# Semaphore waits ahead of the indirect store of expert results in the GpSimd expert loop

A Trainium2 kernel in raw Bass, reviewed for correctness before it was run.

## The reference

~~~python
import numpy as np
import jax
import jax.numpy as jnp
def _softmax(x, axis=-1):
    return jax.nn.softmax(x, axis=axis)
def _gelu(x):
    return jax.nn.gelu(x, approximate=True)
def _silu(x):
    return jax.nn.silu(x)
def _sigmoid(x):
    return jax.nn.sigmoid(x)
def _layernorm(x, axis=-1, eps=1e-05):
    m = jnp.mean(x, axis=axis, keepdims=True)
    v = jnp.var(x, axis=axis, keepdims=True)
    return (x - m) / jnp.sqrt(v + eps)
def _scatter_add(tgt, idx, src, axis=0):
    return tgt.at[idx].add(src)
def _segment_sum(src, seg, n):
    return jax.ops.segment_sum(src, seg, n)
kernel_name = 'mk_seq_preln_d1_jaxref_r8_80a1b8'
def setup_inputs(seed: int=0):
    np.random.seed(seed)
    _w = jnp.asarray
    def _L0_attn_setup():
        import jax, jax.numpy as jnp
        import numpy as np
        HEAD_NUM = 16
        key = jax.random.key(seed)
        ks = jax.random.split(key, 9)
        B, S, D = (4, 256, 128)
        def xavier(k, shape):
            limit = jnp.sqrt(6.0 / (shape[0] + shape[1]))
            return jax.random.uniform(k, shape, jnp.float32, -limit, limit)
        return {'x': jax.random.normal(ks[0], (B, S, D), jnp.float32), 'Wq': xavier(ks[1], (D, D)), 'bq': jnp.zeros((D,), jnp.float32), 'Wk': xavier(ks[2], (D, D)), 'bk': jnp.zeros((D,), jnp.float32), 'Wv': xavier(ks[3], (D, D)), 'bv': jnp.zeros((D,), jnp.float32), 'Wo': xavier(ks[4], (D, D)), 'bo': jnp.zeros((D,), jnp.float32)}
    _L0_attn_in = _L0_attn_setup()
    def _L0_ffn_setup():
        import jax, jax.numpy as jnp
        import numpy as np
        B, S, D, F, E = (2, 256, 128, 512, 8)
        LN_EPS = 1e-05
        def _layer_norm(x, gamma, beta):
            mu = jnp.mean(x, axis=-1, keepdims=True)
            var = jnp.mean(jnp.square(x - mu), axis=-1, keepdims=True)
            return (x - mu) * jax.lax.rsqrt(var + LN_EPS) * gamma + beta
        key = jax.random.key(seed)
        ks = jax.random.split(key, 8)
        def xavier(k, shape):
            fan_in, fan_out = (shape[-1], shape[-2])
            a = jnp.sqrt(6.0 / (fan_in + fan_out))
            return jax.random.uniform(k, shape, jnp.float32, -a, a)
        return {'tgt': jax.random.normal(ks[0], (B, S, D), jnp.float32), 'Wr': xavier(ks[1], (E, D)), 'br': jnp.zeros((E,), jnp.float32), 'W1': xavier(ks[2], (E, F, D)), 'b1': jnp.zeros((E, F), jnp.float32), 'W2': xavier(ks[3], (E, D, F)), 'b2': jnp.zeros((E, D), jnp.float32), 'gamma': jnp.ones((D,), jnp.float32), 'beta': jnp.zeros((D,), jnp.float32)}
    _L0_ffn_in = _L0_ffn_setup()
    _d = {'L0_attn_x': _L0_attn_in['x'], 'L0_attn_Wq': _L0_attn_in['Wq'], 'L0_attn_bq': _L0_attn_in['bq'], 'L0_attn_Wk': _L0_attn_in['Wk'], 'L0_attn_bk': _L0_attn_in['bk'], 'L0_attn_Wv': _L0_attn_in['Wv'], 'L0_attn_bv': _L0_attn_in['bv'], 'L0_attn_Wo': _L0_attn_in['Wo'], 'L0_attn_bo': _L0_attn_in['bo'], 'L0_ffn_Wr': _L0_ffn_in['Wr'], 'L0_ffn_br': _L0_ffn_in['br'], 'L0_ffn_W1': _L0_ffn_in['W1'], 'L0_ffn_b1': _L0_ffn_in['b1'], 'L0_ffn_W2': _L0_ffn_in['W2'], 'L0_ffn_b2': _L0_ffn_in['b2'], 'L0_ffn_gamma': _L0_ffn_in['gamma'], 'L0_ffn_beta': _L0_ffn_in['beta']}
    _x0 = _d['L0_attn_x']
    _d['L0_attn_x'] = jax.random.normal(jax.random.fold_in(jax.random.key(seed), 1), (8, 512, 128), dtype=_x0.dtype)
    del _x0
    return _d
def reference(L0_attn_x, L0_attn_Wq, L0_attn_bq, L0_attn_Wk, L0_attn_bk, L0_attn_Wv, L0_attn_bv, L0_attn_Wo, L0_attn_bo, L0_ffn_Wr, L0_ffn_br, L0_ffn_W1, L0_ffn_b1, L0_ffn_W2, L0_ffn_b2, L0_ffn_gamma, L0_ffn_beta):
    def _L0_attn_ref(x, Wq, bq, Wk, bk, Wv, bv, Wo, bo):
        import jax, jax.numpy as jnp
        import numpy as np
        HEAD_NUM = 16
        B, S, D = x.shape
        H = HEAD_NUM
        hd = D // H
        def proj(W, b):
            return (x @ W.T + b).reshape(B, S, H, hd).transpose(0, 2, 1, 3)
        Q, K, V = (proj(Wq, bq), proj(Wk, bk), proj(Wv, bv))
        scale = 1.0 / jnp.sqrt(jnp.float32(hd))
        scores = jnp.einsum('bhqd,bhkd->bhqk', Q, K) * scale
        attn = jax.nn.softmax(scores, axis=-1)
        out = jnp.einsum('bhqk,bhkd->bhqd', attn, V)
        out = out.transpose(0, 2, 1, 3).reshape(B, S, D)
        return out @ Wo.T + bo
    def _L0_ffn_ref(tgt, Wr, br, W1, b1, W2, b2, gamma, beta):
        import jax, jax.numpy as jnp
        import numpy as np
        B, S, D, F, E = (2, 256, 128, 512, 8)
        LN_EPS = 1e-05
        def _layer_norm(x, gamma, beta):
            mu = jnp.mean(x, axis=-1, keepdims=True)
            var = jnp.mean(jnp.square(x - mu), axis=-1, keepdims=True)
            return (x - mu) * jax.lax.rsqrt(var + LN_EPS) * gamma + beta
        logits = jnp.einsum('bsd,ed->bse', tgt, Wr) + br
        top_v, top_i = jax.lax.top_k(logits, 2)
        top_w = jax.nn.softmax(top_v, axis=-1)
        n_exp = logits.shape[-1]
        router_w = jnp.sum(jax.nn.one_hot(top_i, n_exp, dtype=top_w.dtype) * top_w[..., None], axis=-2)
        h = jnp.einsum('bsd,efd->bsef', tgt, W1) + b1
        h = jax.nn.relu(h)
        o = jnp.einsum('bsef,edf->bsed', h, W2) + b2
        tgt2 = jnp.einsum('bsed,bse->bsd', o, router_w)
        return _layer_norm(tgt + tgt2, gamma, beta)
    x = L0_attn_x
    x = x + _L0_attn_ref(_layernorm(x, axis=-1), L0_attn_Wq, L0_attn_bq, L0_attn_Wk, L0_attn_bk, L0_attn_Wv, L0_attn_bv, L0_attn_Wo, L0_attn_bo)
    x = x + _L0_ffn_ref(_layernorm(x, axis=-1), L0_ffn_Wr, L0_ffn_br, L0_ffn_W1, L0_ffn_b1, L0_ffn_W2, L0_ffn_b2, L0_ffn_gamma, L0_ffn_beta)
    return x
_drawn_inputs = setup_inputs
def setup_inputs(seed=0):
    import zlib
    import numpy as np
    out = dict(_drawn_inputs(seed))
    spreads = {'L0_attn_bq': (0.0, 0.478),
     'L0_attn_bk': (0.0, 0.8),
     'L0_attn_bv': (0.0, 0.1),
     'L0_attn_bo': (0.0, 0.1),
     'L0_ffn_br': (0.0, 0.1),
     'L0_ffn_b1': (0.0, 0.1),
     'L0_ffn_b2': (0.0, 0.1),
     'L0_ffn_gamma': (1.0, 0.2),
     'L0_ffn_beta': (0.0, 0.1)}
    factors = {}
    for name, (base, spread) in spreads.items():
        noise = np.random.default_rng([zlib.crc32(name.encode()), seed]).standard_normal(out[name].shape)
        drawn = base * np.exp(spread * noise) if base else spread * noise
        out[name] = jnp.asarray(drawn.astype(out[name].dtype))
    for name, factor in factors.items():
        out[name] = (out[name] * factor).astype(out[name].dtype)
    return out
~~~

## The kernel before

This version passed the check below.

Parts that the change does not touch are left out, as marked.

~~~python
from contextlib import ExitStack
import numpy as np
import concourse.bass as bass
from concourse import mybir
ALU = mybir.AluOpType
ACT = mybir.ActivationFunctionType
F32 = mybir.dt.float32
F32R = mybir.dt.float32r
U32 = mybir.dt.uint32
I32 = mybir.dt.int32
AX_X = mybir.AxisListType.X
ds = bass.ds
P = 128
B, S, D = 8, 512, 128
H = 16
HD = D // H
TILES = S // P
QUADS = H // 4
GROUPS = QUADS * TILES
E = 8
F = 512
FC = F // P
N = B * S
HALVES = 2
SLOTS = HALVES * P
REGION = N + SLOTS
GOALS = 4
TAILS = E // HALVES
ROW = D + 4
NOWHERE = 1 << 20
SCALE = float(np.float32(1.0) / np.sqrt(np.float32(HD)))
EPS = 1e-5
SCORE_ROWS = 3 * HD
SHIFT_ROW = SCORE_ROWS
ST_LAG = 5
PV_LAG = 7
FIRST_BEAT = -11
LAST_BEAT = GROUPS * (B - 1) + 46
LOOP_FROM = 37
LOOPS = 5
SIDES = 14
HIGHS = 10
PLACE_STEPS = 1 + TILES + 5
S_BANKS = 3
ST_BANKS = 2
PT_SLOTS = 4
# ... lines 47 to 72 left out
SIDE = {}
# ... lines 74 to 117 left out
def layer(nc, x, Wq, bq, Wk, bk, Wv, bv, Wo, bo, Wr, br, W1, b1, W2, b2, gamma, beta, out):
    sent = nc.dram_tensor("sent", (E * REGION, ROW), F32, kind="Internal").ap()
    results = nc.dram_tensor("results", (2 * N, D), F32, kind="Internal").ap()
    unread = nc.dram_tensor("unread", (HALVES, TILES), F32, kind="Internal").ap()
    with ExitStack() as ctx:
        def sb(name, shape, dt=F32):
            return ctx.enter_context(nc.sbuf_tensor(name, shape, dt))
# ... lines 125 to 146 left out
def attention(nc, x, Wq, bq, Wk, bk, Wv, bv, Wo, bo, Wr, br, W1, b1, W2, beta, kept, sent):
    xres, ident, fill = kept.xres, kept.ident, kept.fill
    with ExitStack() as ctx:
        def sb(name, shape, dt=F32):
            return ctx.enter_context(nc.sbuf_tensor(name, shape, dt))
        def sem(name):
            return ctx.enter_context(nc.semaphore(name))
        def psum(name, banks=1):
            return ctx.enter_context(nc.psum_tensor(name, [P, banks, 512], F32))
# ... lines 156 to 772 left out
                    t.wait(pe, pv_copied, q + 1, QUADS)
                    if isinstance(t.turn, int) and (b := t.every(GROUPS, 42, B)) is not None:
                        t.wait(pe, logits_read, b + 1, 1)
                    if q + 3 <= QUADS * B:
                        t.wait(pe, shift_added, q + 3, QUADS)
                    else:
                        t.wait(pe, o_normed, q, QUADS)
                    for j in range(TILES):
                        ins = nc.tensor.transpose(turn_psum[:, 0, P * j:P * j + P], pvs[:, q % 2, P * j:P * j + P],
                                                  ident[:])
                    ins.then_inc(o_turned, 1)
                if (b := t.every(GROUPS, 39, B)) is not None:
                    t.wait(pe, side_done, SIDE["X2T", b] + 1, SIDES)
                    t.wait(pe, o_normed, min(QUADS * b + 7, QUADS * B), QUADS)
                    if isinstance(t.turn, int) and b > 0:
                        t.wait(pe, counts_read, b, 1)
                    for j in range(TILES):
                        ins = mm(turn_psum[:, 0, E * j:E * j + E], xt2[:, P * j:P * j + P], wrt[:],
                                 start=True, stop=True)
                    ins.then_inc(logits_made, 1)
                if (b := t.every(GROUPS, 43, B)) is not None:
                    t.wait(pe, load_done, b + 1, 1)
                    t.wait(pe, o_normed, min(QUADS * b + 8, QUADS * B), QUADS)
                    flat = load[:].rearrange("p j e -> p (j e)")
                    mm(turn_psum[:, 0, 0:TILES * E], before[:], flat, start=True, stop=True)
                    mm(turn_psum[:, 0, TILES * E:2 * TILES * E], ones_sq[:], flat, start=True, stop=True)\
                        .then_inc(counts_made, 1)
            def side(t):
                if not side_task(t.T):
                    return
                kind, of = side_task(t.T)
                i = SIDE[kind, of]
                t.wait(pe, side_done, i, SIDES)
                c = of % QUADS
                if kind == "XT":
                    t.wait(pe, xn_done, of + 1, 1)
                    for j in range(TILES):
                        ins = nc.tensor.transpose(side_psum[:, 0, P * j:P * j + P], xn[:, j, :], ident[:])
                elif kind in ("K", "Q"):
                    w = 0 if kind == "K" else 1
                    ins = split3(side_psum[:, 0, :], wh[:, w, c, :], wl[:, w, c, :], xth[:], xtl[:])
                elif kind == "X2T":
                    t.wait(pe, xn2_done, of + 1, 1)
                    for j in range(TILES):
                        ins = nc.tensor.transpose(side_psum[:, 0, P * j:P * j + P], xrow[:, 0, j, 0:D], ident[:])
                elif kind == "V":
                    for j in range(TILES):
                        cols = slice(64 * (of % 2), 64 * (of % 2) + 64)
                        ins = split3(side_psum[:, 0, 64 * j:64 * j + 64], xth[:, P * j:P * j + P],
                                     xtl[:, P * j:P * j + P], wvh[:, cols], wvl[:, cols])
                elif kind == "OT":
                    t.wait(pe, o_normed, QUADS * (of + 1), QUADS)
                    for j in range(TILES):
                        ins = nc.tensor.transpose(side_psum[:, 0, P * j:P * j + P], onorm[:, j, :], ident[:])
                else:
                    for j in range(TILES):
                        ins = split3(side_psum[:, 0, P * j:P * j + P], oth[:, P * j:P * j + P],
                                     otl[:, P * j:P * j + P], woh[:], wol[:])
                ins.then_inc(side_made, 1)
            def values(t):
                n = t.pv()
                if n is None:
                    return
                q = n // 4
                t.wait(pe, exp_done, 4 * n + 4, 4 * GROUPS)
                if n % 4 == 0:
                    t.wait(pe, side_done, SIDE["V", q // 2] + 1, SIDES)
                    if q > 0:
                        t.wait(pe, pv_copied, q, QUADS)
                for g in range(4):
                    ins = mm(pv_psum[32 * g:32 * g + 32, 0, :], vst[:, n % 4, 4 * (q % QUADS) + g, :],
                             pt[:, n % PT_SLOTS, g, :], start=(n % 4 == 0), stop=(n % 4 == 3))
                ins.then_inc(pv_made, 1)
            def beat(t):
                scores(t, 0)
                scores_t(t, 0)
                scores(t, 1)
                scores_t(t, 1)
                scores(t, 2)
                turn(t)
                side(t)
                scores_t(t, 2)
                scores(t, 3)
                scores_t(t, 3)
                values(t)
                for n in expert_weights(t):
                    if n % E == 0:
                        pe.wait_ge((w1_loaded, w2_loaded)[n // E], 16)
                    if n >= 2:
                        pe.wait_ge(high, n - 1)
                        pe.wait_ge(low, min(n - 1, E))
                    for c in range(FC):
                        src = w1raw[:, FC * n + c, :] if n < E else w2raw[:, n - E, P * c:P * c + P]
                        ins = nc.tensor.transpose(weights_bank(n)[:, P * c:P * c + P], src, ident[:])
                    ins.then_inc(turned, 1)
                if t.T == 2:
                    pe.wait_ge(b1_loaded, 16)
                    nc.tensor.transpose(turn_psum[:, 0, 0:E * FC], b1raw, ident[0:E * FC, 0:E * FC])\
                        .then_inc(b1_turned, 1)
            beats(pe, beat)
            kept.count_turns("tensor", pe, table_ready)
def experts(nc, gamma, b2, kept, sent, results, unread, out):
    with ExitStack() as ctx:
        def sb(name, shape, dt=F32):
            return ctx.enter_context(nc.sbuf_tensor(name, shape, dt))
        def sem(name):
            return ctx.enter_context(nc.semaphore(name))
        def psum(name, banks=1):
            return ctx.enter_context(nc.psum_tensor(name, [P, banks, 512], F32))
        ident, w1h, w1l, w2t, b1c = kept.ident, kept.w1h, kept.w1l, kept.w2t, kept.b1c
        gammab, b2b = sb("gammab", [P, D]), sb("b2b", [P, E, D])
        eps2, power2 = sb("eps2", [P, TILES]), sb("power2", [P, TILES])
        lot = sb("lot", [P, HALVES, ROW])
        goals = sb("goals", [P, GOALS, HALVES, 2], U32)
        ysum = sb("ysum", [P, HALVES, D])
        xh, xl = sb("xh", [P, SLOTS], F32R), sb("xl", [P, SLOTS], F32R)
        hid = sb("hid", [P, FC, SLOTS])
        res = sb("res", [P, HALVES, D])
        goal_now = sb("goal_now", [P, HALVES], U32)
        got = sb("got", [P, 2, TILES * B, D])
        z1 = sb("z1", [P, TILES, D])
        z = sb("z", [P, 2, TILES, D])
        stats3 = sb("stats3", [P, 2, TILES, 6])
        moments3 = sb("moments3", [P, 2, TILES, 2])
        vareps3, rstd3 = sb("vareps3", [P, 2, TILES]), sb("rstd3", [P, 2, TILES])
        zero4, minus_mean, shift3 = sb("zero4b", [P, TILES]), sb("minus_mean3", [P, 2, TILES]), sb("shift3", [P, 2, TILES])
        normed = sb("normed", [P, 2, TILES, D])
        scaled = sb("scaled", [P, 2, TILES, D])
        h_psum = psum("h_psum", FC)
        y_psum = psum("y_psum", HALVES)
        x_psum = psum("x_psum")
        const_ready, b2_loaded, y_summed = sem("const_ready"), sem("b2_loaded"), sem("y_summed")
        rows_stored = [sem(f"rows_stored{h}") for h in range(HALVES)]
        lot_loaded, lot_turned, goals_taken = (sem(n) for n in ("lot_loaded", "lot_turned", "goals_taken"))
        xh_done, xl_done, h_made, relu_act, y_made, y_done = (
            sem(n) for n in ("xh_done", "xl_done", "h_made", "relu_act", "y_made", "y_done"))
        got_in = [sem("got_in_even"), sem("got_in_odd")]
        z1_done, z_done, s3_done, m3_done, v3_done, r3_done = (
            sem(n) for n in ("z1_done", "z_done", "s3_done", "m3_done", "v3_done", "r3_done"))
        n_done, g_done, fin_done, stored, shift_done = (
            sem(n) for n in ("n_done", "g_done", "fin_done", "stored", "shift3_done"))
        block = ctx.enter_context(nc.Block())
        def counts_of(name, eng):
            turns = kept.turns[name]
            first = [0]
            for e in range(E):
                first.append(eng.snap(turns[e] + first[e], min_val=e + 1, max_val=LOTS))
            return turns, first
        LOTS = 2 * N // SLOTS + E
        sent_e = sent.rearrange("(e r) c -> e r c", e=E)
        def stored_count(lots):
            return lots * 16 + 16
        @block.sync
        def _(sp):
            turns, first = counts_of("sync", sp)
            def load(v, src):
                sp.wait_ge(lot_turned, v + 1)
                sp.wait_ge(goals_taken, v + 1)
                sp.dma_start(lot[:], src.rearrange("(h p) c -> p h c", p=P)).then_inc(lot_loaded, 16)
            for e in range(E):
                with sp.Fori(0, turns[e]) as i:
                    at = sp.snap(i * SLOTS, min_val=0, max_val=N - SLOTS)
                    v = sp.snap(first[e] + i, min_val=0, max_val=LOTS)
                    load(v, sent_e[e, ds(at, SLOTS), :])
            total = first[E]
            load(total, sent_e[0, 0:SLOTS, :])
            got_from = results.rearrange("(k t p) d -> p k t d", k=2, p=P)
            def fetch(at, parity):
                for k in range(2):
                    sp.dma_start(got[:, k, at, :], got_from[:, k, at, :]).then_inc(got_in[parity], 16)
            for h in range(HALVES):
                sp.wait_ge(rows_stored[h], stored_count(total))
            for b in range(2):
                fetch(slice(b * TILES, b * TILES + TILES), b)
            with sp.Fori(1, B // 2) as pair:
                for parity in range(2):
                    at = sp.snap((pair * 2 + parity) * TILES, min_val=2 * TILES, max_val=(B - 1) * TILES)
                    sp.wait_ge(got_in[parity], pair * 32)
                    fetch(ds(at, TILES), parity)
            out_tiles = out.rearrange("b (j p) d -> p b j d", p=P)
            with sp.Fori(0, B) as b:
                to = sp.snap(b + 0, min_val=0, max_val=B - 1)
                at = sp.snap(b * TILES, min_val=0, max_val=(B - 1) * TILES)
                sp.wait_ge(fin_done, b + 1)
                sp.dma_start(out_tiles[:, ds(to, 1)], got[:, 0:1, ds(at, TILES), :]).then_inc(stored, 16)
            sp.wait_ge(stored, 16 * B)
        @block.gpsimd
        def _(pool):
            nc.gpsimd.memset(eps2[:], EPS)
            nc.gpsimd.memset(power2[:], -0.5)
            nc.gpsimd.memset(zero4[:], 0.0).then_inc(const_ready, 1)
            pool.wait_ge(const_ready, 1)
            for h in range(HALVES):
                pool.dma_start(unread[h:h + 1, :], zero4[0:1, :]).then_inc(rows_stored[h], stored_count(0))
            turns, first = counts_of("gpsimd", pool)
            for e in range(E):
                with pool.Fori(0, turns[e]) as i:
                    u = first[e] + i
                    for h in range(HALVES):
                        pool.wait_ge(y_done, (u * HALVES + h + 1) * 2)
                        nc.gpsimd.indirect_dma_start(
                            out=results, out_offset=bass.IndirectOffsetOnAxis(
                                ap=goal_now[:, h:h + 1], axis=0),
                            in_=res[:, h, :], in_offset=None, bounds_check=2 * N - 1, oob_is_err=False)\
                            .then_inc(rows_stored[h], 16)
            def scale(b, parity):
                pool.wait_ge(m3_done, b + 1)
                nc.gpsimd.tensor_tensor(vareps3[:, parity], moments3[:, parity, :, 1], eps2[:], ALU.add).then_inc(v3_done, 1)
                nc.gpsimd.tensor_tensor(minus_mean[:, parity], zero4[:], moments3[:, parity, :, 0], ALU.subtract)\
                    .then_inc(v3_done, 1)
                pool.wait_ge(v3_done, b * 2 + 2)
                nc.gpsimd.tensor_tensor(rstd3[:, parity], vareps3[:, parity], power2[:], ALU.pow).then_inc(r3_done, 1)
                pool.wait_ge(r3_done, b + 1)
                nc.gpsimd.tensor_tensor(shift3[:, parity], minus_mean[:, parity], rstd3[:, parity], ALU.mult)\
                    .then_inc(shift_done, 1)
            def total_of(b, parity):
                pool.wait_ge(g_done, b + 1)
                at = tiles(b)
                nc.gpsimd.tensor_tensor(got[:, 0, at, :], scaled[:, parity], kept.xres[:, at, :], ALU.add)\
                    .then_inc(fin_done, 1)
            scale(0, 0)
            scale(1, 1)
            with pool.Fori(1, B // 2) as pair:
                for parity in range(2):
                    scale(pair * 2 + parity, parity)
                    total_of(pair * 2 + parity - 2, parity)
            total_of(B - 2, 0)
            total_of(B - 1, 1)
        @block.scalar
        def _(act):
            act.wait_ge(lot_loaded, 16)
            act.dma_start(b2b[:], b2.rearrange("(a e) d -> a e d", a=1).to_broadcast([P, E, D])).then_inc(b2_loaded, 16)
            act.dma_start(gammab[:], gamma.rearrange("(a d) -> a d", a=1).to_broadcast([P, D])).then_inc(b2_loaded, 16)
            turns, first = counts_of("scalar", act)
            def split_high(count):
                act.wait_ge(lot_turned, count)
                nc.scalar.copy(xh[:], x_psum[:, 0, 0:SLOTS]).then_inc(xh_done, 1)
            split_high(2)
            for e in range(E):
                with act.Fori(0, turns[e]) as i:
                    u = first[e] + i
                    for f in range(FC):
                        act.wait_ge(h_made, u * FC + f + 1)
                        nc.scalar.activation(hid[:, f, :], h_psum[:, f, 0:SLOTS], ACT.Relu,
                                             bias=b1c[:, FC * e + f:FC * e + f + 1]).then_inc(relu_act, 1)
                    split_high(u + 3)
            def norm(b, parity):
                act.wait_ge(shift_done, b + 1)
                for j in range(TILES):
                    ins = nc.scalar.activation(normed[:, parity, j, :], z[:, parity, j, :], ACT.Identity,
                                               bias=shift3[:, parity, j:j + 1], scale=rstd3[:, parity, j:j + 1])
                ins.then_inc(n_done, 1)
            with act.Fori(0, B // 2) as pair:
                for parity in range(2):
                    norm(pair * 2 + parity, parity)
        @block.vector
        def _(dve):
            nc.vector.memset(z1[:, 0, 0:1], 0.0).then_inc(y_summed, HALVES)
            nc.vector.memset(z1[:, 0, 1:2], 0.0).then_inc(goals_taken, 1)
            nc.vector.memset(z1[:, 0, 2:3], 0.0).then_inc(lot_turned, 1)
            turns, first = counts_of("vector", dve)
            def split_low(count):
                dve.wait_ge(xh_done, count)
                nc.vector.tensor_tensor(xl[:], x_psum[:, 0, 0:SLOTS], xh[:].bitcast(F32), ALU.subtract)\
                    .then_inc(xl_done, 1)
            def take_goals(v):
                dve.wait_ge(lot_loaded, v * 16 + 16)
                nc.vector.tensor_copy(goals[:, ds(v & (GOALS - 1), 1)],
                                      lot[:, :, D:D + 2].bitcast(U32).unsqueeze(1)).then_inc(goals_taken, 1)
            take_goals(0)
            split_low(1)
            for e in range(E):
                if e == 0:
                    dve.wait_ge(b2_loaded, 16 * 2)
                with dve.Fori(0, turns[e]) as i:
                    u = first[e] + i
                    take_goals(u + 1)
                    split_low(u + 2)
                    for h in range(HALVES):
                        dve.wait_ge(y_made, u * HALVES + h + 1)
                        nc.vector.tensor_tensor(ysum[:, h, :], y_psum[:, h, 0:D], b2b[:, e, :], ALU.add)\
                            .then_inc(y_summed, 1)
                        dve.wait_ge(rows_stored[h], stored_count(u))
                        dve.wait_ge(y_summed, u * HALVES + HALVES + h + 1)
                        nc.vector.tensor_copy(goal_now[:, h:h + 1], goals[:, u & (GOALS - 1), h, 0:1])\
                            .then_inc(y_done, 1)
                        nc.vector.tensor_scalar(res[:, h, :], ysum[:, h, :],
                                                goals[:, u & (GOALS - 1), h, 1:2].bitcast(F32), None,
                                                ALU.mult).then_inc(y_done, 1)
            def scale(b, parity):
                if not isinstance(b, int) or b > 1:
                    dve.wait_ge(fin_done, b - 1)
                dve.wait_ge(n_done, b + 1)
                nc.vector.tensor_tensor(scaled[:, parity], normed[:, parity],
                                        gammab[:].unsqueeze(1).to_broadcast([P, TILES, D]), ALU.mult).then_inc(g_done, 1)
            def combine(b, parity, fetched):
                dve.wait_ge(got_in[parity], fetched * 32)
                at = tiles(b)
                nc.vector.tensor_tensor(z1[:], got[:, 0, at, :], kept.xn2[:, at, :], ALU.add).then_inc(z1_done, 1)
                dve.wait_ge(z1_done, b + 1)
                if not isinstance(b, int) or b > 1:
                    dve.wait_ge(n_done, b - 1)
                nc.vector.tensor_tensor(z[:, parity], z1[:], got[:, 1, at, :], ALU.add).then_inc(z_done, 1)
                dve.wait_ge(z_done, b + 1)
                for j in range(TILES):
                    ins = nc.vector.bn_stats(stats3[:, parity, j, :], z[:, parity, j, :])
                ins.then_inc(s3_done, 1)
                dve.wait_ge(s3_done, b + 1)
                if not isinstance(b, int) or b > 1:
                    scale(b - 2, parity)
                for j in range(TILES):
                    ins = nc.vector.bn_aggr(moments3[:, parity, j, :], stats3[:, parity, j, :])
                ins.then_inc(m3_done, 1)
            combine(0, 0, 1)
            combine(1, 1, 1)
            combine(2, 0, 2)
            combine(3, 1, 2)
            with dve.Fori(2, B // 2) as pair:
                for parity in range(2):
                    combine(pair * 2 + parity, parity, pair + 1)
            scale(B - 2, 0)
            scale(B - 1, 1)
        @block.tensor
        def _(pe):
            mm = nc.tensor.matmul
            turns, first = counts_of("tensor", pe)
            def turn_lot(v):
                pe.wait_ge(lot_loaded, v * 16 + 16)
                for h in range(HALVES):
                    ins = nc.tensor.transpose(x_psum[:, 0, P * h:P * h + P], lot[:, h, 0:D], ident[:])
                ins.then_inc(lot_turned, 1)
            turn_lot(0)
            for e in range(E):
                with pe.Fori(0, turns[e]) as i:
                    u = first[e] + i
                    pe.wait_ge(xh_done, u + 1)
                    pe.wait_ge(xl_done, u + 1)
                    for f in range(FC):
                        k = FC * e + f
                        dst = h_psum[:, f, 0:SLOTS]
                        mm(dst, w1h[:, k, :], xh[:], start=True, stop=False)
                        mm(dst, w1h[:, k, :], xl[:], start=False, stop=False)
                        mm(dst, w1l[:, k, :], xh[:], start=False, stop=True).then_inc(h_made, 1)
                    turn_lot(u + 1)
                    for h in range(HALVES):
                        pe.wait_ge(y_summed, u * HALVES + h + 1)
                        for f in range(FC):
                            if h == 0:
                                pe.wait_ge(relu_act, u * FC + f + 1)
                            ins = mm(y_psum[:, h, 0:D], hid[:, f, P * h:P * h + P], w2t[:, FC * e + f, :],
                                     start=(f == 0), stop=(f == FC - 1))
                        ins.then_inc(y_made, 1)
_INS = ["L0_attn_x", "L0_attn_Wq", "L0_attn_bq", "L0_attn_Wk", "L0_attn_bk", "L0_attn_Wv", "L0_attn_bv",
        "L0_attn_Wo", "L0_attn_bo", "L0_ffn_Wr", "L0_ffn_br", "L0_ffn_W1", "L0_ffn_b1", "L0_ffn_W2",
        "L0_ffn_b2", "L0_ffn_gamma", "L0_ffn_beta"]
def kernel(**inputs):
    import numpy as _np
    import concourse.bacc as _bacc
    from concourse import mybir as _mybir
    from concourse.bass_utils import run_bass_kernel_spmd as _run
    nc = _bacc.Bacc("TRN2", target_bir_lowering=False, num_devices=1)
    arrays, args = {}, []
    for name in _INS:
        a = _np.ascontiguousarray(inputs[name])
        arrays[f"in_{name}_dram"] = a
        args.append(nc.dram_tensor(f"in_{name}_dram", a.shape, _mybir.dt.from_np(a.dtype), kind="ExternalInput").ap())
    args.append(nc.dram_tensor("out_0_dram", (B, S, D), _mybir.dt.float32, kind="ExternalOutput").ap())
    layer(nc, *args)
    r = _run(nc, [arrays], core_ids=[0])
    return r.results[0]["out_0_dram"]
~~~

## The change

The GpSimd queue of `experts` scatters each half lot of weighted expert outputs from `res` to the DRAM tensor `results`, at the row numbers held in `goal_now`. The store follows the Vector engine's `y_done` count. The change states a second precondition at the store: the constants that this queue sets up at its start must be complete, which is expressed by a wait on `const_ready` before each indirect DMA.

~~~diff
--- before.py
+++ after.py
@@ -969,8 +969,9 @@
                 with pool.Fori(0, turns[e]) as i:
                     u = first[e] + i
                     for h in range(HALVES):
                         pool.wait_ge(y_done, (u * HALVES + h + 1) * 2)
+                        pool.wait_ge(const_ready, 1)
                         nc.gpsimd.indirect_dma_start(
                             out=results, out_offset=bass.IndirectOffsetOnAxis(
                                 ap=goal_now[:, h:h + 1], axis=0),
                             in_=res[:, h, :], in_offset=None, bounds_check=2 * N - 1, oob_is_err=False)\
~~~

## The check

The check is the build for the chip, then a run in the instruction-level simulator with its race detector on. The run must end, and the outputs must be finite and agree with the reference within bounds. The ways it can end:

A. it passes
B. a data race: two accesses to the same memory (SBUF, PSUM or DRAM) that nothing orders, a PSUM bank conflict among them
C. a semaphore race: a wait that different increments can meet, or an increment or clear that is not ordered with a wait and can change what the wait sees
D. deadlock or hang: instructions wait on each other for ever, whether the build finds the cycle, the simulator stops, or the run times out
E. NaN or inf turns up in an output or on the way
F. wrong values: finite, but they differ from the reference by more than the check allows
G. a read of memory that was never written or still holds another tile's data, or an access out of bounds
H. the build refuses the kernel: no space, an operand or instruction that the hardware rules do not allow, or a check of the builder such as low-precision accumulation
I. the chip stops the program with an error

## The review, before the run

The diff adds one instruction, `pool.wait_ge(const_ready, 1)`, inside `pool.Fori(0, turns[e])`, once per half. No address, shape, dtype, increment or existing wait changes.

**Can the new wait block?** In the code of `experts`, `const_ready` has one producer: `nc.gpsimd.memset(zero4[:], 0.0).then_inc(const_ready, 1)`. The same queue already executes `pool.wait_ge(const_ready, 1)` before the two `unread` DMAs, ahead of every loop. The count is therefore 1 before the first trip. The wait is `>=` and takes nothing away, and no line of `experts` lowers or clears the semaphore. At most LOTS = 2·4096/256 + 8 = 40 lots run, so at most 80 extra waits run, and each is already met.

**Can it be met by the wrong increment?** Only one increment of 1 exists and the threshold is 1, so the wait is not ambiguous. No DMA increments this semaphore, so partial DMA counts cannot satisfy it.

**Does the old ordering survive?** `pool.wait_ge(y_done, (u * HALVES + h + 1) * 2)` still precedes the DMA on the same queue. If only the nearer wait is attached to the DMA, the `y_done` wait still stops the sequencer first. The kernel already uses this form: `load` on sync has waits on `lot_turned` and `goals_taken` before one `dma_start`, and TensorE waits on `xh_done` and `xl_done` before a matmul.

**Counts of `y_done`.** DVE increments it twice per half, for `goal_now` and then `res`. After half h of lot u the count is 4u + 2h + 2, which equals the waited value. Both operands have landed before the scatter. The maximum is 160.

**Reuse of `goal_now` and `res`.** DVE waits `rows_stored[h] >= stored_count(u)` = 16u + 16 before rewriting either. The `unread` DMA contributes 16, and the u earlier scatters of that half contribute 16 each. All are needed, so the previous scatter of the half is complete.

**Cycle.** Pool waits on DVE's `y_done`, and DVE waits on Pool's earlier `rows_stored`. The new wait depends only on a memset that is already complete, so it adds no edge to that loop. Sync's final wait is `stored_count(total)`, at most 656, and the number of increments is unchanged.

**Fetch after store.** Sync still waits on both `rows_stored` semaphores before reading `results`. The new wait does not move any increment.

**Build.** The threshold is an immediate, so no new register or snap is needed. No SBUF, PSUM or semaphore is allocated. Two consecutive waits before an operation are ordinary in this kernel.

**Bounds and uninitialised reads.** `bounds_check=2 * N - 1` = 8191 with `oob_is_err=False` is unchanged, as are the indices from `goals`.

**PSUM and numerics.** The GpSimd loop does not touch PSUM, and no arithmetic changes. The cost is a little sequencer time per half. Every consumer of the scatter is held by a counted semaphore, so a small delay changes no ordering.

**Least trust.** The adjacent pair of waits before an indirect DMA deserves the least, because the `y_done` threshold comes from a register and may have to stand as its own instruction. Queue order and the existing two-wait DMAs close that suspicion. The wait is redundant, since the store reads neither `zero4`, `eps2` nor `power2`, but it is harmless.

Chances: A 96%, B 1%, C 1%, D 0.5%, E 0.2%, F 0.3%, G 0.2%, H 0.7%, I 0.1%.

Forecast: A.

## The result

The version passed the check.

## An earlier try

An earlier version of this change failed with a data race:

~~~text
RaceCondition: Single-core race (core 0)
WRITE(fence2) without proper synchronization with prior op WRITE(fence2) which is Pool instruction #283, but this WRITE is only synchronized with Pool instructions through #280.
Prior Instruction I-6151 :  PL TensorTensor wait:S[y_done]>=R[Pool_tmp_6148] out=[dt.float32@fence2_set:[[2, 128], [1, 1]]] in=[dt.float32@zero4b_set:[[4, 128], [1, 1]], dt.float32@zero4b_set:[[4, 128], [1, 1]]] op=AluOpType.add 
Current Instruction I-6160 :  PL TensorTensor wait:S[y_done]>=R[Pool_tmp_6157] out=[dt.float32@fence2_set:[[2, 128], [1, 1]]] in=[dt.float32@zero4b_set:[[4, 128], [1, 1]], dt.float32@zero4b_set:[[4, 128], [1, 1]]] op=AluOpType.add 
~~~

From that version to this one:

~~~diff
--- before.py
+++ after.py
@@ -883,19 +883,18 @@
         gammab, b2b = sb("gammab", [P, D]), sb("b2b", [P, E, D])
         eps2, power2 = sb("eps2", [P, TILES]), sb("power2", [P, TILES])
         lot = sb("lot", [P, HALVES, ROW])
         goals = sb("goals", [P, GOALS, HALVES, 2], U32)
         ysum = sb("ysum", [P, HALVES, D])
         xh, xl = sb("xh", [P, SLOTS], F32R), sb("xl", [P, SLOTS], F32R)
         hid = sb("hid", [P, FC, SLOTS])
         res = sb("res", [P, HALVES, D])
         goal_now = sb("goal_now", [P, HALVES], U32)
-        fence2 = sb("fence2", [P, HALVES])
         got = sb("got", [P, 2, TILES * B, D])
         z1 = sb("z1", [P, TILES, D])
         z = sb("z", [P, 2, TILES, D])
         stats3 = sb("stats3", [P, 2, TILES, 6])
         moments3 = sb("moments3", [P, 2, TILES, 2])
         vareps3, rstd3 = sb("vareps3", [P, 2, TILES]), sb("rstd3", [P, 2, TILES])
         zero4, minus_mean, shift3 = sb("zero4b", [P, TILES]), sb("minus_mean3", [P, 2, TILES]), sb("shift3", [P, 2, TILES])
         normed = sb("normed", [P, 2, TILES, D])
         scaled = sb("scaled", [P, 2, TILES, D])
@@ -965,19 +964,19 @@
             pool.wait_ge(const_ready, 1)
             for h in range(HALVES):
                 pool.dma_start(unread[h:h + 1, :], zero4[0:1, :]).then_inc(rows_stored[h], stored_count(0))
             turns, first = counts_of("gpsimd", pool)
             for e in range(E):
                 with pool.Fori(0, turns[e]) as i:
                     u = first[e] + i
                     for h in range(HALVES):
                         pool.wait_ge(y_done, (u * HALVES + h + 1) * 2)
-                        nc.gpsimd.tensor_tensor(fence2[:, 0:1], zero4[:, 0:1], zero4[:, 0:1], ALU.add)
+                        pool.wait_ge(const_ready, 1)
                         nc.gpsimd.indirect_dma_start(
                             out=results, out_offset=bass.IndirectOffsetOnAxis(
                                 ap=goal_now[:, h:h + 1], axis=0),
                             in_=res[:, h, :], in_offset=None, bounds_check=2 * N - 1, oob_is_err=False)\
                             .then_inc(rows_stored[h], 16)
             def scale(b, parity):
                 pool.wait_ge(m3_done, b + 1)
                 nc.gpsimd.tensor_tensor(vareps3[:, parity], moments3[:, parity, :, 1], eps2[:], ALU.add).then_inc(v3_done, 1)
                 nc.gpsimd.tensor_tensor(minus_mean[:, parity], zero4[:], moments3[:, parity, :, 0], ALU.subtract)\
~~~

## Why

The change adds a wait that is already met, so it holds for two reasons. It cannot block, and it removes no ordering that was there before.

**It cannot block.** The only increment of `const_ready` in `experts` is on `nc.gpsimd.memset(zero4[:], 0.0).then_inc(const_ready, 1)`. The same Pool queue already stops at `pool.wait_ge(const_ready, 1)` before the `unread` DMAs, and both stand in code order ahead of every `pool.Fori(0, turns[e])`. Nothing in `experts` lowers the semaphore. At most 40 lots with two halves each give 80 repeats of a test that is already true. A threshold of 2 would have hung Pool at its first scatter, since only one increment exists (not run).

**The real guard stays.** `goal_now` and `res` are written by the Vector engine and read by the scatter. `pool.wait_ge(y_done, (u * HALVES + h + 1) * 2)` still stands before the DMA on the same queue. The Vector engine adds two per half, so after half h of lot u the count is 4u + 2h + 2, which is the threshold. Had `const_ready` replaced this wait, nothing would have ordered the scatter after its two operands (not run).

**Buffer reuse is untouched.** The Vector engine waits for `rows_stored[h]` to reach 16u + 16 before it rewrites either buffer. The initial DMA gives 16, and each of the u earlier scatters of that half gives 16. The diff moves none of these increments, so the final waits of the sync queue still match.

**What the earlier try decides.** It had an instruction in the same position: `nc.gpsimd.tensor_tensor(fence2[:, 0:1], zero4[:, 0:1], zero4[:, 0:1], ALU.add)`. It wrote column 0 for both halves and carried no `then_inc`, so no semaphore in the code counted its completion. The detector reported two Pool writes to `fence2`: the later "is only synchronized with Pool instructions through #280", while the earlier is "#283". Both ran on one engine and both waited on `y_done`. The `y_done` wait orders Pool after the Vector engine; it did not carry far enough back to cover the previous Pool write. That nothing reads `fence2` did not excuse it.

The GPSIMD page of the Trainium skill says that consecutive Pool instructions are no barrier between the Q7 cores. Its measured case is a read of partitions that another core wrote; here both instructions cover the same partitions, so each core rewrites its own, and the page does not show that this pair goes wrong on the chip. The detector asks for an order all the same.

The present version keeps the position and drops the write. A semaphore wait has no output, so no pair of `fence2` accesses is left to order.

**What the evidence does not settle.** In the earlier try the tool prints "wait:S[y_done]>=R[Pool_tmp_6148]" on the TensorTensor, so a register-held wait can ride on the instruction after it. How the two waits of the passing version are attached is not shown. The race stopped the earlier try, so whether it had a further fault is unknown. The pass shows the new wait to be harmless under this check, not useful: the version without it passed too, and the store reads none of `zero4`, `eps2` and `power2`.

## On a chip

The pass leaves open how the chip's Pool queue handles the register-held `y_done` wait followed by the `const_ready` wait before a software-generated indirect DMA; no chip run is shown. The Trainium skill's page on DMA bandwidth and descriptors says that semaphore waits happen on the issuing sequencer before dispatch, which supports the order in the code.

## The review in hindsight

The forecast was right. The deciding step was to find the single producer of `const_ready` and to see that "The same queue already executes `pool.wait_ge(const_ready, 1)` before the two `unread` DMAs, ahead of every loop", which leaves the new wait nothing to wait for.

The second step that mattered was checking that `y_done` still stands before the DMA, and working out 4u + 2h + 2 on both sides. Together they close deadlock, ambiguous waits and a lost operand guard.

The place named as least trusted, the adjacent pair of waits, was a reasonable one. The review closed it from queue order and from DMAs elsewhere in the kernel that already follow two waits, and the run bears out that the form builds. It also said plainly that the wait is redundant, which matches the code. No real flaw shows.

## What to carry to other kernels

When a change adds a wait, count the increments that can meet it, look for an earlier place on the same queue where it is already met, and check that the older wait that guards the operands still stands. When a change adds a dummy engine instruction as a fence, treat its output as a real buffer: here the detector asked for an order between two Pool writes to the same bytes, though one engine issued both and nobody reads the result. A wait on another engine's semaphore does not by itself order an engine against its own previous write.
